# Layer-0 schedule: the last group of 32 chunks split into two groups of 16, with the finishing of blocks rearranged around it

A Trainium2 kernel in raw Bass, reviewed for correctness before it was run.

## The reference

~~~python
import numpy as np
import jax
import jax.numpy as jnp
def _softmax(x, axis=-1):
    return jax.nn.softmax(x, axis=axis)
def _gelu(x):
    return jax.nn.gelu(x, approximate=True)
def _silu(x):
    return jax.nn.silu(x)
def _sigmoid(x):
    return jax.nn.sigmoid(x)
def _layernorm(x, axis=-1, eps=1e-05):
    m = jnp.mean(x, axis=axis, keepdims=True)
    v = jnp.var(x, axis=axis, keepdims=True)
    return (x - m) / jnp.sqrt(v + eps)
def _scatter_add(tgt, idx, src, axis=0):
    return tgt.at[idx].add(src)
def _segment_sum(src, seg, n):
    return jax.ops.segment_sum(src, seg, n)
kernel_name = 'mk_gnn_preln_d2_gnn_r8_1e8d78'
def setup_inputs(seed: int=0):
    np.random.seed(seed)
    _w = jnp.asarray
    def _rec_inputs():
        import jax
        import jax.numpy as jnp
        _gk = jax.random.key(seed)
        x = -0.0001126 + 1 * jax.random.normal(jax.random.fold_in(_gk, 1), (3750, 256), jnp.float32)
        src = jax.random.randint(jax.random.fold_in(_gk, 2), (120000,), 0, 3750, jnp.int32)
        dst = jnp.minimum((3750 * jax.random.uniform(jax.random.fold_in(_gk, 3), (120000,)) ** 2.0).astype(jnp.int32), 29999)
        _o = jnp.argsort(dst, stable=True)
        src = src[_o]
        dst = dst[_o]
        edge_type_8 = jax.random.randint(jax.random.fold_in(_gk, 12), (120000,), 0, 8, jnp.int32)
        return (x, src, dst, edge_type_8)
    x, src, dst, edge_type_8 = _rec_inputs()
    def _L0_gnn_setup():
        import jax, jax.numpy as jnp
        import numpy as np
        N_NODES = 3750
        N_EDGES = 60000
        IN_FEAT = 256
        OUT_FEAT = 256
        N_RELS = 8
        N_HEADS = 4
        HEAD_DIM = OUT_FEAT // N_HEADS
        LEAKY_SLOPE = 0.2
        key = jax.random.key(seed)
        ks = jax.random.split(key, 8)
        inputs = jax.random.normal(ks[0], (N_NODES, IN_FEAT), dtype=jnp.float32)
        conv_weights = jax.random.normal(ks[1], (N_RELS, N_HEADS, IN_FEAT, HEAD_DIM), dtype=jnp.float32) * (1.0 / np.sqrt(IN_FEAT))
        attn_l = jax.random.normal(ks[2], (N_RELS, N_HEADS, HEAD_DIM), dtype=jnp.float32) * 0.1
        attn_r = jax.random.normal(ks[3], (N_RELS, N_HEADS, HEAD_DIM), dtype=jnp.float32) * 0.1
        h_bias = jax.random.normal(ks[4], (OUT_FEAT,), dtype=jnp.float32) * 0.02
        edge_src = jax.random.randint(ks[5], (N_EDGES,), 0, N_NODES, dtype=jnp.int32)
        edge_dst = jax.random.randint(ks[6], (N_EDGES,), 0, N_NODES, dtype=jnp.int32)
        edge_type = jax.random.randint(ks[7], (N_EDGES,), 0, N_RELS, dtype=jnp.int32)
        return {'inputs': inputs, 'conv_weights': conv_weights, 'attn_l': attn_l, 'attn_r': attn_r, 'h_bias': h_bias, 'edge_src': edge_src, 'edge_dst': edge_dst, 'edge_type': edge_type}
    _L0_gnn_all = _L0_gnn_setup()
    _L0_gnn_in = {k: v for k, v in _L0_gnn_all.items() if k in ('conv_weights', 'attn_l', 'attn_r', 'h_bias')}
    del _L0_gnn_all
    def _L1_gnn_setup():
        import jax, jax.numpy as jnp
        import numpy as np
        N_NODES = 2500
        N_EDGES = 80000
        D = 256
        N_RELS = 8
        N_BASES = 4
        LN_EPS = 1e-05
        key = jax.random.key(seed)
        ks = jax.random.split(key, 8)
        node_feats = jax.random.normal(ks[0], (N_NODES, D), dtype=jnp.float32)
        src = jax.random.randint(ks[1], (N_EDGES,), 0, N_NODES, dtype=jnp.int32)
        dst = jax.random.randint(ks[2], (N_EDGES,), 0, N_NODES, dtype=jnp.int32)
        edge_types = jax.random.randint(ks[3], (N_EDGES,), 0, N_RELS, dtype=jnp.int32)
        basis = jax.random.normal(ks[4], (N_BASES, D, D), dtype=jnp.float32) * (1.0 / np.sqrt(D))
        comp = jax.random.normal(ks[5], (N_RELS, N_BASES), dtype=jnp.float32) * (1.0 / np.sqrt(N_BASES))
        loop_w = jax.random.normal(ks[6], (D, D), dtype=jnp.float32) * (1.0 / np.sqrt(D))
        h_bias = jnp.zeros((D,), dtype=jnp.float32)
        ln_gamma = jnp.ones((D,), dtype=jnp.float32)
        ln_beta = jnp.zeros((D,), dtype=jnp.float32)
        return {'node_feats': node_feats, 'src': src, 'dst': dst, 'edge_types': edge_types, 'basis': basis, 'comp': comp, 'loop_w': loop_w, 'h_bias': h_bias, 'ln_gamma': ln_gamma, 'ln_beta': ln_beta}
    _L1_gnn_all = _L1_gnn_setup()
    _L1_gnn_in = {k: v for k, v in _L1_gnn_all.items() if k in ('basis', 'comp', 'loop_w', 'h_bias', 'ln_gamma', 'ln_beta')}
    del _L1_gnn_all
    return {'x': x, 'src': src, 'dst': dst, 'edge_type_8': edge_type_8, 'L0_gnn_conv_weights': _L0_gnn_in['conv_weights'], 'L0_gnn_attn_l': _L0_gnn_in['attn_l'], 'L0_gnn_attn_r': _L0_gnn_in['attn_r'], 'L0_gnn_h_bias': _L0_gnn_in['h_bias'], 'L1_gnn_basis': _L1_gnn_in['basis'], 'L1_gnn_comp': _L1_gnn_in['comp'], 'L1_gnn_loop_w': _L1_gnn_in['loop_w'], 'L1_gnn_h_bias': _L1_gnn_in['h_bias'], 'L1_gnn_ln_gamma': _L1_gnn_in['ln_gamma'], 'L1_gnn_ln_beta': _L1_gnn_in['ln_beta']}
def reference(x, src, dst, edge_type_8, L0_gnn_conv_weights, L0_gnn_attn_l, L0_gnn_attn_r, L0_gnn_h_bias, L1_gnn_basis, L1_gnn_comp, L1_gnn_loop_w, L1_gnn_h_bias, L1_gnn_ln_gamma, L1_gnn_ln_beta):
    import jax
    import jax.numpy as jnp
    def _L0_gnn_ref(inputs, conv_weights, attn_l, attn_r, h_bias, edge_src, edge_dst, edge_type):
        import jax, jax.numpy as jnp
        import numpy as np
        N_NODES = 3750
        N_EDGES = 60000
        IN_FEAT = 256
        OUT_FEAT = 256
        N_RELS = 8
        N_HEADS = 4
        HEAD_DIM = OUT_FEAT // N_HEADS
        LEAKY_SLOPE = 0.2
        feat_all = jnp.einsum('ni,rhid->rnhd', inputs, conv_weights)
        feat_src_e = feat_all[edge_type, edge_src]
        feat_dst_e = feat_all[edge_type, edge_dst]
        el = jnp.sum(feat_src_e * attn_l[edge_type], axis=-1)
        er = jnp.sum(feat_dst_e * attn_r[edge_type], axis=-1)
        e = jax.nn.leaky_relu(el + er, negative_slope=LEAKY_SLOPE)
        m = jax.ops.segment_max(e, edge_dst, num_segments=N_NODES)
        ex = jnp.exp(e - m[edge_dst])
        denom = jax.ops.segment_sum(ex, edge_dst, num_segments=N_NODES)
        alpha = ex / denom[edge_dst]
        h = jax.ops.segment_sum(alpha[..., None] * feat_src_e, edge_dst, num_segments=N_NODES)
        h = h.reshape(N_NODES, OUT_FEAT) + h_bias
        return h
    def _L1_gnn_ref(node_feats, src, dst, edge_types, basis, comp, loop_w, h_bias, ln_gamma, ln_beta):
        import jax, jax.numpy as jnp
        import numpy as np
        N_NODES = 2500
        N_EDGES = 80000
        D = 256
        N_RELS = 8
        N_BASES = 4
        LN_EPS = 1e-05
        W = jnp.einsum('rb,bio->rio', comp, basis)
        h_all = jnp.einsum('ni,rio->nro', node_feats, W)
        msgs = h_all[src, edge_types]
        agg = jax.ops.segment_sum(msgs, dst, num_segments=node_feats.shape[0])
        rgcn_out = agg + node_feats @ loop_w + h_bias
        h = jax.nn.gelu(rgcn_out + node_feats, approximate=False)
        mu = jnp.mean(h, axis=-1, keepdims=True)
        var = jnp.mean(jnp.square(h - mu), axis=-1, keepdims=True)
        return (h - mu) * jax.lax.rsqrt(var + LN_EPS) * ln_gamma + ln_beta
    h = jnp.maximum(_layernorm(x, axis=-1), 0.0)
    x = x + _L0_gnn_ref(h, L0_gnn_conv_weights, L0_gnn_attn_l, L0_gnn_attn_r, L0_gnn_h_bias, src, dst, edge_type_8)
    h = jnp.maximum(_layernorm(x, axis=-1), 0.0)
    x = x + _L1_gnn_ref(h, src, dst, edge_type_8, L1_gnn_basis, L1_gnn_comp, L1_gnn_loop_w, L1_gnn_h_bias, L1_gnn_ln_gamma, L1_gnn_ln_beta)
    return x
_drawn_inputs = setup_inputs
def setup_inputs(seed=0):
    import zlib
    import numpy as np
    out = dict(_drawn_inputs(seed))
    spreads = {'L1_gnn_h_bias': (0.0, 0.455), 'L1_gnn_ln_gamma': (1.0, 0.2), 'L1_gnn_ln_beta': (0.0, 0.1)}
    factors = {'L0_gnn_h_bias': 2.68}
    for name, (base, spread) in spreads.items():
        noise = np.random.default_rng([zlib.crc32(name.encode()), seed]).standard_normal(out[name].shape)
        drawn = base * np.exp(spread * noise) if base else spread * noise
        out[name] = jnp.asarray(drawn.astype(out[name].dtype))
    for name, factor in factors.items():
        out[name] = (out[name] * factor).astype(out[name].dtype)
    return out
~~~

## The kernel before

This version passed the check below.

Parts that the change does not touch are left out, as marked.

~~~python
from contextlib import ExitStack
import concourse.bass as bass
import numpy as np
from concourse import mybir
N, E, D, NREL, NH, HD = 3750, 120000, 256, 8, 4, 64
NB = 30
TAIL = N - (NB - 1) * 128
PAIRS = (E + NB * 255) // 256
CH = 2 * PAIRS
G = 32
KT = -(-CH // 128)
PAD = KT * 128 - CH
GROUPS = [(PAD, G - PAD)] + [(k, G) for k in range(G, KT * 128, G)]
SLOTS = E // 128 + NB
TWOS = (SLOTS - NB) // 2 * 2
END1 = G + TWOS
GROUPS1 = [(k, min(G, END1 - k)) for k in range(0, END1, G)]
UNITS = [(k, 1) for k in range(G - (SLOTS - TWOS), G)] + [(k, 2) for k in range(G, END1, 2)]
ENT = 2 * NB + 3
ENDS = [(3 * i, 3 * i + 3, 3 * i + 4, 3 * i + 5, 3 * i + 6) for i in range(8)] + [
    (24, 26, 27, 28, 29), (26, 27, 29, 29, None), (27, NB, 30, None, None)]
ER, EC = 125, 960
PARTS = (slice(0, 112), slice(112, ER))
EP = E + 128
ROW0 = D + NH
WIDE = NREL * (ROW0 + NH)
CW = 424
FAR = 1048576.0
NEG = -1e30
CUT = 1e31
BIG = float(2.0**100)
F32, I32, BF16, FR = mybir.dt.float32, mybir.dt.int32, mybir.dt.bfloat16, mybir.dt.float32r
UPPER = -4096
ND = 5
CUTS = 15
SIGNS = 21
TURN = 25
EASED = 15
ALU = mybir.AluOpType
ACT = mybir.ActivationFunctionType
AX = mybir.AxisListType.X
VE, SE, SYE = mybir.EngineType.DVE, mybir.EngineType.Activation, mybir.EngineType.SP
def program(nc, x, src, dst, et, w0, al, ar, hb0, basis, comp, loopw, hb1, gam, bet, out):
    tab0 = nc.dram_tensor("tab0", [NB * 128 * NREL, ROW0], F32).ap()
    tab1 = nc.dram_tensor("tab1", [NB * 128 * NREL, D], F32).ap()
    w1d = nc.dram_tensor("w1d", [128, 2, 2048], F32).ap()
    xn = nc.dram_tensor("xn", [NB, 128, D], F32).ap()
    tab1p = tab1.rearrange("(q r) f -> q (r f)", r=NREL)
    sdst = nc.dram_tensor("sdst", [EP, 1], F32).ap()
    skey = nc.dram_tensor("skey", [EP, 1], F32).ap()
    okey = nc.dram_tensor("okey", [E], F32).ap()
    place = nc.dram_tensor("place", [N, 1], F32).ap()
    dlt = nc.dram_tensor("dlt", [KT * 128, 128], BF16).ap()
    typ = nc.dram_tensor("typ", [KT * 128, 128], BF16).ap()
    qd = nc.dram_tensor("qd", [KT * 128, 127], F32).ap()
    maskd = nc.dram_tensor("maskd", [6, KT, 4, 4, G], F32).ap()
    rtot = nc.dram_tensor("rtot", [ER], F32).ap()
    ctx = ExitStack()
    with ctx:
        def sb(name, shape, dt=F32):
            return ctx.enter_context(nc.sbuf_tensor(name, shape, dt))
        def sem(name):
            return ctx.enter_context(nc.semaphore(name))
        def over(name, shape, dt, at):
            return nc.alloc_sbuf_tensor_at(name, shape, dt, offset=at)[tuple(slice(None) for _ in shape)]
        X = sb("X", [128, NB, D])
        acc_at = nc.sbuf_base
        x_at = acc_at - 4 * NB * D
        ACC = sb("ACC", [128, NB * ROW0])
        z_at = nc.sbuf_base
        Z = sb("Z", [128, 2 * G * ROW0])
        FE = Z.rearrange("p (s k f) -> p s k f", s=2, f=ROW0)
        STF = Z[:, 0:2 * NREL * ROW0].rearrange("p (s n) -> p s n", s=2)
        ST = Z[:, 0:2 * NREL * ROW0].rearrange("p (s r f) -> p s r f", s=2, f=ROW0)
        z0 = 2 * NREL * ROW0
        W0 = Z[:, z0:z0 + 4096].rearrange("p (c n) -> p c n", c=2)
        BAS = Z[:, z0 + 4096:z0 + 6144].rearrange("p (c b o) -> p c b o", c=2, b=4)
        PRD = Z[:, z0 + 6144:z0 + 8192]
        oh_at = nc.sbuf_base
        OHZ = sb("OHZ", [128, 2 * G * 128])
        OH = OHZ.rearrange("p (s k d) -> p s k d", s=2, d=128)
        ERB = ACC[:, 6656:6656 + NB * 32]
        DLB = OHZ[:, G * 128:].bitcast(BF16).rearrange("p (s k e) -> p s k e", s=2, e=128)
        ALR = (OHZ[:, 4800:6848], Z[:, z0 + 4096:z0 + 6144])
        DN, SN, TN, KN, JN = (OHZ[0:ER, EC * i:EC * (i + 1)] for i in range(5))
        TK = OHZ[:, 4800:5824].rearrange("p (t e) -> p t e", e=128)
        TL = OHZ[:, 5824:6848].rearrange("p (t e) -> p t e", e=128)
        H = OHZ[:, 6848:7360].rearrange("p (s f) -> p s f", s=2)
        MR = OHZ[0:48, 7360:7872].rearrange("p (g h k) -> p g h k", g=4, h=4)
# ... lines 90 to 92 left out
        DL = sb("DL", [128, KT * 128], BF16)
        KI = sb("KI", [128, KT * 128], I32)
        td_at = nc.sbuf_base
        TD = sb("TD", [128, KT, 128])
        TY = TD[:, :, :].rearrange("p t e -> p (t e)").bitcast(BF16).rearrange("p (s c) -> p s c", s=2)
        iob = sb("iob", [128, 128])
        IDX = sb("IDX", [128, 130])
# ... lines 100 to 108 left out
        WH = over("wh0", [128, 2, WIDE], FR, acc_at)
        WX = over("wx0", [128, 2, WIDE], FR, z_at + 4 * z0 + 32768)
        HX = over("hx0", [128, 2, 2, 256], FR, acc_at + 8 * WIDE)
        W1 = over("w1", [128, 2, 2048], F32, x_at)
        ST1 = over("st1", [128, 4, 512], F32, x_at + 16384)
        XB = over("xb", [128, 2, D], F32, x_at + 24576)
        HT = over("ht", [128, 2, 128], F32, x_at + 26624)
        LWS = over("lws", [128, 2, D], F32, x_at + 27648)
        HB0 = over("hb0s", [128, D], F32, x_at + 29696)
        HB1 = over("hb1s", [1, D], F32, wex_at)
        HXA = over("hxa", [128, 2, ND, 256], FR, dl_at)
        ELB = sb("ELB", [128, ND, 32])
        MT = ACC[:, 5632:7680]
# ... lines 122 to 153 left out
        ERM = sb("ERM", [128, 1024])
        TLB = ERM[:, 0:512].bitcast(BF16).rearrange("p (t e) -> p t e", e=128)
        TYB = ERM[:, 512:1024].bitcast(BF16).rearrange("p (t e) -> p t e", e=128)
        ERG = sb("ERG", [128, G // 2, 96], BF16)
        TI = OHZ[:, 1920:2944].bitcast(I32).rearrange("p (t e) -> p t e", e=128)
# ... lines 159 to 165 left out
        TDF = TD[:, :, :].rearrange("p t e -> p (t e)")
# ... lines 167 to 170 left out
        EV = sb("EV", [128, G * 4])
        E2 = sb("E2", [128, G * 4])
        QQ = sb("QQ", [128, 129])
        FBW = sb("FBW", [128, 2, 128])
        FW, BW = FBW[:, 0, :], FBW[:, 1, :]
        MXZ = sb("MXZ", [128, 2, 128])
        MX, ZR = MXZ[:, 0, :], MXZ[:, 1, :]
        EX = sb("EX", [128, 128])
        HTL = HT, FBW, MXZ
        PK = sb("PK", [128, 2])
        RV = sb("RV", [1, 2, 128])
        MK = sb("MK", [1, 6, 128])
        MA = sb("MA", [128, 6, KT])
        MB = sb("MB", [128, 4, KT])
        MC = sb("MC", [128, 2, KT])
        sf = sb("sf", [1, 128])
        tb = sb("tb", [1, 128])
        CF = sb("CF", [1, 2, 128])
        CC = sb("CC", [128, 2])
# ... lines 190 to 201 left out
        PB = [ctx.enter_context(nc.psum_tensor(f"PB{i}", [128, 512], F32)) for i in range(8)]
# ... lines 203 to 205 left out
        def sort_if_needed(e):
# ... lines 207 to 225 left out
            def piece(i, second):
# ... lines 227 to 249 left out
                if second:
                    link(e.tensor_tensor(pos, cnt, rank, ALU.add))
                    link(e.tensor_copy(qn[:, 1:2], pos))
                    at = bass.IndirectOffsetOnAxis(ap=qn[:, 1:2], axis=0)
                    e.indirect_dma_start(sdst, at, dcf, None).then_inc(q_p[second], 16)
                    e.indirect_dma_start(skey, at, key, None).then_inc(q_p[second], 16)
                    hold(q_p[second], (i + 1) * 32)
                hold(q_s[second], (i + 1) * 16)
# ... lines 258 to 326 left out
        d_fe = [[sem(f"d_fe{i}{j}") for j in range(4)] for i in range(2)]
        d_wj = sem("d_wj")
        d_out = sem("d_out")
        d_rows = sem("d_rows")
        NG = len(GROUPS)
        full = (NB - 1) * 128
        XS = ((0, 2), (2, 6), (6, 14), (14, 22), (22, NB - 1))
        NORMS = [(0, 2), (2, 3), (3, 6)] + [(a, a + 3) for a in range(6, NB, 3)]
        NPAIR = CH // 2
        NUNIT = len(UNITS)
        FIN = len(NORMS) + 1
        VISITS = KT // 2
        def x_of(k):
            return next((i for i, (a, b) in enumerate(XS) if k < b), len(XS))
        def norm_of(b):
            return next(i for i, (a, c) in enumerate(NORMS) if b < c) + 1
        def hx_of(b, i):
            return HXA[:, i, b, :] if b < ND else HX[:, i, b % 2, :]
        def product_no(b, j):
            if b < ND:
                return 4 * b + j + 1 if j < 4 else 4 * ND + b + 1
            return 5 * b + j + 1
        def reuses_hx(b):
            return b >= ND + 2
        def pair_no(g, q):
            return (GROUPS[g][0] - PAD) // 2 + q
        def units_before(k):
            return sum(a < k for a, n in UNITS)
# ... lines 355 to 357 left out
        def quarters(g):
            return -(-GROUPS[g][1] // 8)
        def batch_no(g, c):
            return sum(quarters(i) for i in range(g)) + c // 8
        def halves(g):
            return 2 if GROUPS[g][1] > 4 else 1
        def scored(g, half):
            return sum(halves(i) for i in range(g)) + half + 1
        def all_scored(g):
            return scored(g, halves(g) - 1)
        def mask_loads(g):
            return 1 if GROUPS[g][1] == G else 4
        def added_in_turn(g):
            return 0 if GROUPS[g][1] <= 8 else 9 if g == NG - 1 else 4
        def cuts(g):
            return 5, 8, 11
        def early(g):
            return 6 if 0 < g < NG - 2 else 4
        def landed(layer, g, k):
            if layer == 0:
                return d_fe[g % 2][0], sum(16 * GROUPS[i][1] for i in range(g % 2, g + 1, 2))
            before = sum(16 * GROUPS[i][1] for i in range(g % 2, NG, 2)) if k == 0 else 0
            return d_fe[g % 2][k], before + sum(16 * (part(i, c) == k) for i in range(g % 2, g + 1, 2) for c in range(GROUPS1[i][1])
                                               if not absent(GROUPS1[i][0] + c))
        def part(g, c):
            return c // 4 if g == len(GROUPS1) - 1 else c // 8
        def absent(k):
            return k < UNITS[0][0]
        def rows0(g):
            return FE[:, g % 2, 0:GROUPS[g][1], :]
        def rows1(g, k):
            return FE[:, g % 2, k, 0:D]
        def added_by(g):
            return NPAIR + units_before(GROUPS1[g][0] + GROUPS1[g][1])
        def finished_in(g):
            return g - 4
        def product_of(r, j):
            return 5 * NB + (5 * r if r < finished_in(NG - 1) else 4 * r + finished_in(NG - 1)) + j + 1
        def own_product(r):
            return product_of(r, 4) if r < finished_in(NG - 1) else product_of(NB, 0) + r - finished_in(NG - 1)
        def moved(r, j):
            return 3 * NB + 4 * r + j + 1
        LATE = finished_in(NG - 1)
        def flip_bank(r):
            return PB[4 if r >= LATE else 1]
        def quarter_bank(r, j):
            return PB[2 + j % 2 if r >= LATE else (0, 6, 7, 1)[j]]
        def own_bank(r):
            return PB[2 + r - LATE if r >= LATE else 0]
        def flipped(r):
            return HTL[max(r - LATE, 0)]
        def block_rows(e, engine, r, t):
            if r == NB - 1:
                return t[full:full + min(128, t.shape[0] - full)]
            at = nc.values_load_multi_w_load_instructions(
                nbi[0:1, r:r + 1], engines=[engine], min_val=0, max_val=(NB - 2) * 128, skip_runtime_bounds_check_because=
                "the table of ranks holds the numbers of blocks 0 to NB - 2, times 128")[1]
            return t[bass.ds(at[0], 128)]
        class Order:
            def __init__(self, own):
# ... lines 418 to 441 left out
        def by_chunk(t):
            return t.rearrange("(t p) -> p t", p=128)
        ctx.enter_context(nc.allow_non_contiguous_dma(reason="columns of at most 125 words"))
        block = ctx.enter_context(nc.Block())
        @block.sync
        def _(sp):
# ... lines 448 to 553 left out
            load_types(1)
            def load_block(r):
                if r > 1:
                    sp.wait_ge(s_h, NB + r - 1)
                    sp.wait_ge(d_xn[r % 2], 16 * (r // 2))
                t = block_rows(sp, SYE, r, x)
                sp.dma_start(XB[0:t.shape[0], r % 2, :], t).then_inc(d_xb[r % 2], 16)
            def store_block(r):
                sp.wait_ge(s_xn, r + 1)
                sp.dma_start(xn[r], XB[:, r % 2, :]).then_inc(d_xn[r % 2], 16)
            def store_table(r):
                t = block_rows(sp, SYE, r, tab1p)
                for j in range(4):
# ... lines 567 to 579 left out
            sp.wait_ge(s_prm, 1)
            load_block(0)
            load_block(1)
            for g in range(NG):
                if g + 1 < NG:
# ... lines 585 to 588 left out
                if g + 2 < NG:
                    sp.wait_ge(s_sc, all_scored(g))
                    load_targets(g + 2)
                    sp.wait_ge(s_ty, all_scored(g))
                    load_types(g + 2)
                r = finished_in(g)
                if 0 <= r < LATE:
                    store_block(r)
                    load_block(r + 2)
                    store_table(r)
            sp.wait_ge(s_fx, NG)
            for i, t in ((2, gam), (3, bet)):
                sp.dma_start(rows[:, i, :], t.rearrange("(o n) -> o n", o=1).to_broadcast([128, D])).then_inc(d_rows, 16)
            store_block(LATE)
            load_block(LATE + 2)
            store_block(LATE + 1)
            store_table(LATE)
            store_block(LATE + 2)
            store_table(LATE + 1)
            store_table(LATE + 2)
            for i in range(2):
                sp.wait_ge(d_xn[i], 16 * NB // 2)
            for j in range(4):
                sp.wait_ge(d_st[j], 16 * NB)
            sp.wait_ge(s_own, NB)
            for b in range(0, NB, 5):
                sp.dma_start(X[:, b:b + 5, :], xn[b:b + 5].rearrange("b p f -> p b f")).then_inc(d_back, 16)
            for b in range(NB):
                t = block_rows(sp, SYE, b, out)
                sp.wait_ge(s_pl, b + 1)
                sp.dma_start(t, X[0:t.shape[0], b, :]).then_inc(d_out, 16)
            sp.wait_ge(d_out, NB * 16)
        @block.gpsimd
        def _(pool):
# ... lines 623 to 635 left out
            pool.iota(key16[:, :], [[32, 4], [1, 4]], base=0, channel_multiplier=0,
                      allow_small_or_imprecise_dtypes=True).then_inc(*o.of())
            pool.iota(kid[:, :], [[128, KT]], base=0, channel_multiplier=1,
                      allow_small_or_imprecise_dtypes=True).then_inc(*o.of())
            pool.wait_ge(*o.last())
            pool.affine_select(out=ident[:, :], in_=ident[:, :], compare_op=ALU.not_equal, fill=1.0,
                               base=0, pattern=[[-1, 128]], channel_multiplier=1).then_inc(*o.of(s_const))
            pool.affine_select(out=MX[:, :], in_=MX[:, :], compare_op=ALU.not_equal, fill=1.0,
                               base=-127, pattern=[[-1, 128]], channel_multiplier=1).then_inc(*o.of())
            pool.affine_select(out=ZR[:, :], in_=ZR[:, :], compare_op=ALU.not_equal, fill=1.0,
                               base=127, pattern=[[-1, 128]], channel_multiplier=1).then_inc(*o.of(s_const))
            for j in range(4):
# ... lines 648 to 681 left out
            for t in range(KT):
                at = bass.IndirectOffsetOnAxis(ap=offi[:, t:t + 1], axis=0)
                pool.indirect_dma_start(TD[:, t, :], None, sdst, at).then_inc(d_off, 16)
                pool.indirect_dma_start(TK[:, t, :], None, skey, at).then_inc(d_off, 16)
            pool.wait_ge(d_off, 16 * 2 * KT)
            relation_weights(1, range(7, NREL))
            def fetch(layer, g, tab, width):
                k0, n = (GROUPS, GROUPS1)[layer][g]
                for k in range(n):
# ... lines 691 to 707 left out
                    to = FE[:, g % 2, k, 0:width] if layer else rows0(g)[:, k, :]
                    pool.indirect_dma_start(to, None, tab, at).then_inc(d_fe[g % 2][part(g, k) * layer], 16)
            pool.wait_ge(s_mm, 5 * NB)
            pool.wait_ge(s_ev, 3 * NB)
# ... lines 712 to 719 left out
            for t in range(KT):
                at = bass.IndirectOffsetOnAxis(ap=offi1[:, t:t + 1], axis=0)
                pool.indirect_dma_start(TD[:, t, :], None, sdst, at).then_inc(d_off, 16)
                pool.indirect_dma_start(ERM[:, 128 * t:128 * t + 128], None, skey, at).then_inc(d_off, 16)
            pool.wait_ge(d_off, 16 * 4 * KT)
            pool.tensor_tensor(TD[:, :, :], TD[:, :, :], lo1[:, :].unsqueeze(2).to_broadcast([128, KT, 128]),
# ... lines 726 to 732 left out
        def _(dv):
# ... lines 734 to 737 left out
            dv.tensor_copy(idb[:, :], ident[:, :]).then_inc(*o.of())
            dv.tensor_copy(pid[:, 0:1], kid[:, 0:1]).then_inc(*o.of())
            dv.wait_ge(*o.last())
            dv.tensor_scalar(pid[:, 1:2], pid[:, 0:1], 28, 2, ALU.bitwise_and, ALU.logical_shift_right).then_inc(*o.of())
# ... lines 742 to 924 left out
            def edge_counts():
# ... lines 926 to 928 left out
                dv.memset(MK[0:1, 0, 0:1], -1.0).then_inc(*o.of(s_minus))
                i = MA[:, 0, :].bitcast(I32)
                dv.wait_ge(*o.last())
                dv.tensor_copy(i, kid[:, :]).then_inc(*o.of())
                dv.wait_ge(*o.last())
                dv.tensor_scalar(i, i, G - 1, None, ALU.bitwise_and).then_inc(*o.of())
                dv.wait_ge(*o.last())
                dv.tensor_copy(MA[:, 1, :], i).then_inc(*o.of())
                dv.wait_ge(*o.last())
                dv.tensor_scalar(MC[:, 0, :], MA[:, 1, :], 0.0, None, ALU.is_gt).then_inc(*o.of())
                dv.wait_ge(*o.last(2))
                dv.tensor_scalar(MC[:, 1, :], MA[:, 1, :], G - 1.0, None, ALU.is_lt).then_inc(*o.of())
                dv.wait_ge(*o.last(2))
                dv.tensor_scalar(inc[:, :], io30[:, :], 128.0, -0.5, ALU.mult, ALU.add).then_inc(*o.of(s_key))
                yield
                for i in range(4):
                    dv.wait_ge(d_e[i], 16 if i == 2 else 32)
                dv.wait_ge(*o.last(2))
                dv.scalar_tensor_tensor(KN, SN.bitcast(I32), 8.0, TN.bitcast(I32), ALU.mult, ALU.add).then_inc(*o.of(s_key))
                dv.wait_ge(*o.last(2))
                dv.tensor_copy(JN, DN.bitcast(I32)).then_inc(*o.of(s_key))
                dv.wait_ge(*o.last(2))
                dv.tensor_scalar(SN[0:1, 0:128], iob[0:1, :], 233.0, None, ALU.mult).then_inc(*o.of(s_pad))
                dv.wait_ge(*o.last(2))
                dv.memset(SN[0:1, 128:256], FAR).then_inc(*o.of(s_pad))
# ... lines 954 to 972 left out
                dv.wait_ge(*o.last())
                dv.memset(stt[:, NB:NB + 1], float(E)).then_inc(*o.of())
                dv.tensor_reduce(vio[:, :], PB[5][0:1, 286:288], AX, ALU.add).then_inc(*o.of())
                dv.wait_ge(*o.last())
# ... lines 977 to 986 left out
                dv.wait_ge(*o.last())
                dv.tensor_tensor_scan(inc[:, :], nch[:, :], zer[:, :], float(PAD), ALU.add, ALU.add).then_inc(*o.of())
                dv.wait_ge(*o.last())
                dv.tensor_tensor(bse[:, :], inc[:, :], nch[:, :], ALU.subtract).then_inc(*o.of())
                dv.wait_ge(*o.last())
                dv.scalar_tensor_tensor(bse[:, :], bse[:, :], -128.0, rst[:, :], ALU.mult, ALU.add).then_inc(*o.of())
                kb = kid[:, :].unsqueeze(2).to_broadcast([128, KT, NB])
                def over_chunks(t):
                    return t[:, :].unsqueeze(1).to_broadcast([128, KT, NB])
# ... lines 996 to 1010 left out
                dv.wait_ge(*o.last())
                dv.scalar_tensor_tensor(off[:, :], kid[:, :], 128.0, off[:, :], ALU.mult, ALU.add).then_inc(*o.of())
                dv.wait_ge(*o.last())
                dv.tensor_scalar(lo[:, :], kid[:, :], float(PAD), FAR, ALU.is_lt, ALU.mult).then_inc(*o.of())
                dv.wait_ge(*o.last())
                dv.tensor_tensor(off[:, :], off[:, :], lo[:, :], ALU.add).then_inc(*o.of())
                dv.wait_ge(*o.last())
                dv.tensor_scalar(off[:, :], off[:, :], float(E), None, ALU.min).then_inc(*o.of())
                dv.wait_ge(*o.last())
                dv.tensor_copy(offi[:, :], off[:, :]).then_inc(*o.of(s_off))
# ... lines 1021 to 1024 left out
                dv.wait_ge(*o.last())
                dv.tensor_scalar(bkc[:, :], bk[:, :], float(NB - 1), None, ALU.min).then_inc(*o.of(s_bkc))
                yield
                dv.wait_ge(s_bt, 1)
                dv.tensor_copy(bkt[:, :], PB[5][0:KT, 256:384]).then_inc(*o.of())
                dv.wait_ge(*o.last())
                dv.tensor_scalar(b260[:, :], bkt[:, 0:128:2], float(ROW0), None, ALU.mult).then_inc(*o.of())
                dv.wait_ge(*o.last())
                dv.tensor_scalar(b32[:, :], PB[5][0:KT, 384:512:2], 32.0, None, ALU.mult).then_inc(*o.of(s_blk))
                yield from units_first()
            def masks():
# ... lines 1036 to 1054 left out
                dv.wait_ge(*o.last())
                dv.tensor_tensor(ga, gr, MC[:, 0, :], ALU.mult).then_inc(*o.of())
                dv.wait_ge(s_nx, 1)
                dv.wait_ge(*o.last())
                dv.tensor_tensor(gb, dl, cn, ALU.mult).then_inc(*o.of())
                dv.wait_ge(*o.last())
                dv.tensor_tensor(gb, gb, MC[:, 1, :], ALU.mult).then_inc(*o.of())
                dv.wait_ge(*o.last())
                dv.tensor_scalar(MA[:, 0:2, :], MA[:, 0:2, :], 1.0, CUT, ALU.subtract, ALU.mult).then_inc(*o.of())
# ... lines 1064 to 1172 left out
            def onehot0(g, c):
# ... lines 1174 to 1177 left out
                dv.tensor_tensor(OH[:, 0, c:c + w, :], DL[:, k0 + c:k0 + c + w].unsqueeze(2).to_broadcast([128, w, 128]),
                                 (iob[:, :] if c and g == NG - 1 else lanes).unsqueeze(1).to_broadcast([128, w, 128]), ALU.is_equal).then_inc(*o.of(s_oh))
            def scale_rows(g, c):
                s, n = g % 2, GROUPS[g][1]
# ... lines 1182 to 1187 left out
            def attend(g):
# ... lines 1189 to 1220 left out
                L, B = RV[:, 0, 0:R], RV[:, 1, 0:R]
# ... lines 1222 to 1314 left out
            for g in range(NG):
                k0, n = GROUPS[g]
                q0 = pair_no(g, 0)
                begun, before = (added_in_turn(g - 1), GROUPS[g - 1][1] // 2) if g else (0, 0)
                steps = attend(g)
                next(steps)
                next(steps)
                cut = cuts(g)
                for q in range(begun, min(cut[0], before)):
                    add(q0 - before + q, ROW0, 0)
                next(steps)
                for q in range(cut[0], min(cut[1], before)):
                    add(q0 - before + q, ROW0, 0)
                next(steps)
                for q in range(cut[1], min(cut[2], before)):
                    add(q0 - before + q, ROW0, 0)
                next(steps, None)
                scale_rows(g, 0)
                for q in range(cut[2], before):
                    add(q0 - before + q, ROW0, 0)
                if g:
                    rescale(g)
                norm = finish(finished_in(g)) if finished_in(g) >= 0 else iter(())
                if g + 1 < NG:
                    next(norm, None)
                for c in range(8, n, 8):
                    if g == NG - 1:
                        onehot0(g, c)
                    scale_rows(g, c)
                    if c == 8 or g == NG - 1:
                        for q in range(3 * (c // 8 - 1), 3 * (c // 8)):
                            add(q0 + q, ROW0, 0)
                    elif c == 16:
                        add(q0 + 3, ROW0, 0)
                    if c == 8 and g + 1 < NG:
                        next(norm, None)
                if g + 1 < NG:
                    types(g + 1)
                if g + 1 < NG:
                    for c in range(8, n, 8):
                        onehot0(g, c)
                    onehot0(g + 1, 0)
                    load_places(g + 1)
            next(norm, None)
            for q in range(added_in_turn(NG - 1), GROUPS[NG - 1][1] // 2):
                add(pair_no(NG - 1, q), ROW0, 0)
                if q == added_in_turn(NG - 1):
                    next(norm, None)
            for r in range(LATE + 1, NB):
                for _ in finish(r):
                    pass
            for i in range(2):
                dv.wait_ge(s_pt, VISITS + i + 1)
                dv.tensor_copy(KI[:, 512 * i:512 * i + 512], PB[6 + i][:, :]).then_inc(*o.of(s_ki))
            def onehot(g):
                k0, n = GROUPS1[g]
                if g >= 2:
                    dv.wait_ge(s_pair, NPAIR + units_before(k0 - G))
                dv.tensor_tensor(OH[:, g % 2, 0:n, :], DL[:, k0:k0 + n].unsqueeze(2).to_broadcast([128, n, 128]),
                                 lanes.unsqueeze(1).to_broadcast([128, n, 128]), ALU.is_equal).then_inc(*o.of(s_o1))
            dv.wait_ge(d_rows, 2 * 16)
# ... lines 1376 to 1426 left out
        def _(ac):
# ... lines 1428 to 1505 left out
            def turned(g):
                d = DLB[:, g % 2, 0:GROUPS[g][1], :].rearrange("p k e -> p (k e)")
                ac.wait_ge(d_dlb[g % 2], 16 * (g // 2 + 1))
                ac.activation(d, d, ACT.Abs, bias=kid[:, 0:1], scale=-1.0).then_inc(*o.of())
                ac.wait_ge(*o.last())
                ac.activation(d, d, ACT.Relu, bias=ones[:, 0:1], scale=-1.0).then_inc(*o.of())
            def stage(g):
# ... lines 1513 to 1519 left out
                for q in range(n // 2):
                    ac.activation(ERG[:, q, :].rearrange("p (i r) -> p i r", i=3), ER3[:, :, bass.ds(at[q], 32)],
                                  ACT.Copy).then_inc(*o.of(s_eg if q == n // 2 - 1 else None))
            def move_quarter(r, j):
                ac.wait_ge(s_mm, product_of(r, j))
                if r:
                    ac.wait_ge(d_st[j], 16 * r)
                ac.activation(ST1[:, j, :], quarter_bank(r, j)[:, :], ACT.Copy).then_inc(*o.of(s_ev))
            def move_own(r):
                ac.wait_ge(s_mm, own_product(r))
                ac.activation(ACC[:, ROW0 * r:ROW0 * r + D], own_bank(r)[:, 0:D], ACT.Copy).then_inc(*o.of(s_own))
            def normed(r):
                root(r, r + 1, FIN + r)
                ac.wait_ge(s_nm, FIN + r)
                if r:
                    ac.wait_ge(s_tr, NB + r)
                ac.activation(H0[:, 1, :], XB[:, r % 2, :], ACT.Relu, bias=nmr[:, r:r + 1], scale=rs[:, r:r + 1]).then_inc(*o.of(s_h))
            def move_flipped(r):
                ac.wait_ge(s_tr, NB + r + 1)
                ac.activation(flipped(r)[:, :, :].rearrange("p c n -> p (c n)"), flip_bank(r)[:, 0:256], ACT.Copy).then_inc(*o.of(s_ht))
# ... lines 1540 to 1549 left out
            for g in range(NG):
                k0, n = GROUPS[g]
                R = 4 * n
                if g + 1 < NG:
                    turned(g + 1)
                r = finished_in(g - 1)
                if r >= 0:
                    for j in range(4):
                        move_quarter(r, j)
                    move_own(r)
                if g + 1 < NG:
                    stage(g + 1)
                ac.wait_ge(s_z, g + 1)
                ac.activation(fe, fz, ACT.Exp).then_inc(*o.of(s_fx))
                ac.wait_ge(s_zr, g + 1)
                ac.activation(EX[0:R, :], ZR[0:R, :], ACT.Exp).then_inc(*o.of(s_xr))
                r = finished_in(g)
                if r >= 0:
                    normed(r)
                    move_flipped(r)
            for r in range(LATE, NB):
                move_quarter(r, 0)
                if r + 1 < NB:
                    normed(r + 1)
                move_quarter(r, 1)
                move_quarter(r, 2)
                if r + 1 < NB:
                    move_flipped(r + 1)
                move_quarter(r, 3)
            ac.wait_ge(s_oh, batch_no(NG - 1, G))
            for i in range(2):
                ac.wait_ge(s_pt, VISITS + i + 3)
                ac.activation(DL[:, 512 * i:512 * i + 512], PB[i][:, :], ACT.Copy).then_inc(*o.of(s_kt))
            for r in range(LATE, NB):
                move_own(r)
            ac.activation(dn4[:, 0, 0:1], ones[:, 0:1], ACT.Gelu).then_inc(*o.of())
            for i, (first, end, ready, at, then) in enumerate(ENDS):
                ac.wait_ge(s_add, added_by(ready))
                for r in range(first, end):
# ... lines 1589 to 1592 left out
        def _(pe):
# ... lines 1594 to 1600 left out
            def product(upper, lower, to, parts):
                for i, hx in enumerate((upper, lower)):
                    for c in range(2):
                        for u in range(2 - i):
                            last = pe.matmul(to, hx[:, 128 * c:128 * c + 128], parts[u](c),
                                             start=(i == 0 and c == 0 and u == 0), stop=(i == 1 and c == 1))
                last.then_inc(s_mm, 1)
            def columns(b, j):
                if b == 0:
                    pe.wait_ge(s_wh, 2 * j + 2)
                    pe.wait_ge(s_wx, 2 * j + 2)
                if b == ND and j == 0:
                    pe.wait_ge(s_wh, 11)
                    pe.wait_ge(s_wx, 11)
                if j == 0:
                    pe.wait_ge(s_hi, b + 1)
                    pe.wait_ge(s_lo, b + 1)
                if b and j == 0:
                    pe.wait_ge(s_e0, b)
                elif j == 4:
# ... lines 1621 to 1707 left out
            def select(g):
# ... lines 1709 to 1717 left out
                last.then_inc(s_es, 1)
            def late(g, a, b):
                for q in range(a, min(b, GROUPS[g][1] // 2)) if g >= 0 else ():
                    if q % 4 == 0:
# ... lines 1722 to 1725 left out
            def flip_block(r):
# ... lines 1727 to 1731 left out
                pe.transpose(to[:, 128:256], H0[:, 1, 128:256], ident[:, :]).then_inc(s_tr, 1)
            def block_products(r):
                pe.wait_ge(s_ht, r + 1)
                if r == 0:
# ... lines 1736 to 1749 left out
            def own_product_of(r):
                h, to = flipped(r), own_bank(r)
                pe.wait_ge(s_ev, moved(r, 0) if r < LATE else moved(NB - 1, 3))
                pe.matmul(to[:, 0:D], ones[0:1, :], HB1[:, :], start=True, stop=False)
                for c in range(2):
# ... lines 1755 to 1780 left out
            for g in range(NG):
                k0, n = GROUPS[g]
                R = 4 * n
                pe.wait_ge(s_e2, g + 1)
                pe.transpose(PB[4][0:R, 0:128], E2[:, 0:R], ident[:, :]).then_inc(s_et, 1)
                late(g - 1, early(g - 1), 8)
                pe.wait_ge(s_pk, g + 1)
                pe.transpose(PB[5][0:1, 0:R], PK[0:R, 0:1], ident[0:R, 0:R])
                pe.transpose(PB[5][0:1, 128:128 + R], PK[0:R, 1:2], ident[0:R, 0:R]).then_inc(s_row, 1)
                late(g - 1, 8, 9)
                pe.wait_ge(s_cf, g + 1)
                pe.matmul(PB[4][0:R, 256:257], CF[:, 0, 0:R], ones[0:1, 0:1], start=True, stop=True)
                pe.matmul(PB[4][0:R, 257:258], CF[:, 1, 0:R], ones[0:1, 0:1], start=True, stop=True).then_inc(s_cc, 1)
                late(g - 1, 9, 13)
                pe.wait_ge(s_xr, g + 1)
                pe.transpose(PB[5][:, 256:256 + R], EX[0:R, :], ident[0:R, 0:R]).then_inc(s_wt, 1)
                if g:
                    pe.wait_ge(s_fm1, g)
                    pe.matmul(PB[4][:, 400:404], OH[0:1, 0, 0, :], fm, start=True, stop=True).then_inc(s_ff, 1)
                late(g - 1, 13, 16)
                if g + 1 < NG:
                    scores(g + 1, 0)
                late(g, 0, 3)
                if g + 1 < NG and halves(g + 1) > 1:
                    scores(g + 1, 1)
                late(g, 3, 4)
                r = finished_in(g)
                if 0 <= r < LATE:
                    flip_block(r)
                    block_products(r)
                if g + 1 < NG:
                    select(g + 1)
                if 0 <= r < LATE:
                    own_product_of(r)
                    pe.wait_ge(s_own, r + 1)
                if g + 1 < NG:
                    late(g, 4, early(g))
            late(NG - 1, 4, 14)
            flip_block(LATE)
            late(NG - 1, 14, 16)
            block_products(LATE)
            block_products(LATE + 1)
            block_products(LATE + 2)
            pe.wait_ge(s_loc, 4)
            pe.wait_ge(s_add, NPAIR)
            turn_back(lambda t: ERM[:, 128 * t:128 * t + 128], (PB[6], PB[7]))
            turn_back(lambda t: TD[:, t, :], (PB[0], PB[1]))
            for r in range(LATE, NB):
                own_product_of(r)
            pe.wait_ge(s_ki, 2)
            pe.wait_ge(s_kt, VISITS + 2)
            pe.wait_ge(s_own, NB)
            for g in range(len(GROUPS1)):
                pe.wait_ge(s_o1, g + 1)
                for u in units_of(g):
# ... lines 1836 to 1839 left out
_INS = ['x', 'src', 'dst', 'edge_type_8', 'L0_gnn_conv_weights', 'L0_gnn_attn_l', 'L0_gnn_attn_r', 'L0_gnn_h_bias',
        'L1_gnn_basis', 'L1_gnn_comp', 'L1_gnn_loop_w', 'L1_gnn_h_bias', 'L1_gnn_ln_gamma', 'L1_gnn_ln_beta']
def kernel(**inputs):
# ... lines 1843 to 1846 left out
    for name in _INS:
# ... lines 1848 to 1852 left out
        args.append(nc.dram_tensor(f"in_{name}", a.shape, mybir.dt.from_np(a.dtype), kind="ExternalInput").ap())
    o = nc.dram_tensor("out_0", (N, D), F32, kind="ExternalOutput").ap()
# ... lines 1855 to 1858 left out
~~~

## The change

The last attention group of layer 0 is cut into two groups of 16 chunks, so the work left after the final softmax is shorter and one more block finishes inside the group loop. `LATE` becomes a constant, `NB - 2`, so only two blocks remain after the loop instead of three. The segment masks `MC` get an extra cut at `CUT0`, because the carry rows must now stop at a boundary that is not a multiple of `G`. Counts of adds, finishes and stores on every engine are adapted to the new list of groups.

~~~diff
--- before.py
+++ after.py
@@ -9,9 +9,10 @@
 CH = 2 * PAIRS
 G = 32
 KT = -(-CH // 128)
 PAD = KT * 128 - CH
-GROUPS = [(PAD, G - PAD)] + [(k, G) for k in range(G, KT * 128, G)]
+CUT0 = KT * 128 - G // 2
+GROUPS = [(PAD, G - PAD)] + [(k, G) for k in range(G, KT * 128 - G, G)] + [(CUT0 - G // 2, G // 2), (CUT0, G // 2)]
 SLOTS = E // 128 + NB
 TWOS = (SLOTS - NB) // 2 * 2
 END1 = G + TWOS
 GROUPS1 = [(k, min(G, END1 - k)) for k in range(0, END1, G)]
@@ -335,8 +336,9 @@
         NPAIR = CH // 2
         NUNIT = len(UNITS)
         FIN = len(NORMS) + 1
         VISITS = KT // 2
+        LATE = NB - 2
         def x_of(k):
             return next((i for i, (a, b) in enumerate(XS) if k < b), len(XS))
         def norm_of(b):
             return next(i for i, (a, c) in enumerate(NORMS) if b < c) + 1
@@ -367,9 +369,9 @@
             return scored(g, halves(g) - 1)
         def mask_loads(g):
             return 1 if GROUPS[g][1] == G else 4
         def added_in_turn(g):
-            return 0 if GROUPS[g][1] <= 8 else 9 if g == NG - 1 else 4
+            return 0 if GROUPS[g][1] <= 8 else 3 if g == NG - 1 else 4
         def cuts(g):
             return 5, 8, 11
         def early(g):
             return 6 if 0 < g < NG - 2 else 4
@@ -389,16 +391,15 @@
             return FE[:, g % 2, k, 0:D]
         def added_by(g):
             return NPAIR + units_before(GROUPS1[g][0] + GROUPS1[g][1])
         def finished_in(g):
-            return g - 4
+            return g - 4 if g < LATE + 4 else -1
         def product_of(r, j):
-            return 5 * NB + (5 * r if r < finished_in(NG - 1) else 4 * r + finished_in(NG - 1)) + j + 1
+            return 5 * NB + (5 * r if r < LATE else 4 * r + LATE) + j + 1
         def own_product(r):
-            return product_of(r, 4) if r < finished_in(NG - 1) else product_of(NB, 0) + r - finished_in(NG - 1)
+            return product_of(r, 4) if r < LATE else product_of(NB, 0) + r - LATE
         def moved(r, j):
             return 3 * NB + 4 * r + j + 1
-        LATE = finished_in(NG - 1)
         def flip_bank(r):
             return PB[4 if r >= LATE else 1]
         def quarter_bank(r, j):
             return PB[2 + j % 2 if r >= LATE else (0, 6, 7, 1)[j]]
@@ -599,14 +600,11 @@
             sp.wait_ge(s_fx, NG)
             for i, t in ((2, gam), (3, bet)):
                 sp.dma_start(rows[:, i, :], t.rearrange("(o n) -> o n", o=1).to_broadcast([128, D])).then_inc(d_rows, 16)
             store_block(LATE)
-            load_block(LATE + 2)
             store_block(LATE + 1)
             store_table(LATE)
-            store_block(LATE + 2)
             store_table(LATE + 1)
-            store_table(LATE + 2)
             for i in range(2):
                 sp.wait_ge(d_xn[i], 16 * NB // 2)
             for j in range(4):
                 sp.wait_ge(d_st[j], 16 * NB)
@@ -937,8 +935,11 @@
                 dv.wait_ge(*o.last())
                 dv.tensor_scalar(MC[:, 0, :], MA[:, 1, :], 0.0, None, ALU.is_gt).then_inc(*o.of())
                 dv.wait_ge(*o.last(2))
                 dv.tensor_scalar(MC[:, 1, :], MA[:, 1, :], G - 1.0, None, ALU.is_lt).then_inc(*o.of())
+                for i, at in ((0, CUT0), (1, CUT0 - 1)):
+                    dv.wait_ge(*o.last(2))
+                    dv.scalar_tensor_tensor(MC[:, i, :], kid[:, :], float(at), MC[:, i, :], ALU.not_equal, ALU.mult).then_inc(*o.of())
                 dv.wait_ge(*o.last(2))
                 dv.tensor_scalar(inc[:, :], io30[:, :], 128.0, -0.5, ALU.mult, ALU.add).then_inc(*o.of(s_key))
                 yield
                 for i in range(4):
@@ -1334,10 +1335,9 @@
                     add(q0 - before + q, ROW0, 0)
                 if g:
                     rescale(g)
                 norm = finish(finished_in(g)) if finished_in(g) >= 0 else iter(())
-                if g + 1 < NG:
-                    next(norm, None)
+                next(norm, None)
                 for c in range(8, n, 8):
                     if g == NG - 1:
                         onehot0(g, c)
                     scale_rows(g, c)
@@ -1345,23 +1345,20 @@
                         for q in range(3 * (c // 8 - 1), 3 * (c // 8)):
                             add(q0 + q, ROW0, 0)
                     elif c == 16:
                         add(q0 + 3, ROW0, 0)
-                    if c == 8 and g + 1 < NG:
+                    if c == 8:
                         next(norm, None)
                 if g + 1 < NG:
                     types(g + 1)
                 if g + 1 < NG:
                     for c in range(8, n, 8):
                         onehot0(g, c)
                     onehot0(g + 1, 0)
                     load_places(g + 1)
-            next(norm, None)
             for q in range(added_in_turn(NG - 1), GROUPS[NG - 1][1] // 2):
                 add(pair_no(NG - 1, q), ROW0, 0)
-                if q == added_in_turn(NG - 1):
-                    next(norm, None)
-            for r in range(LATE + 1, NB):
+            for r in range(LATE, NB):
                 for _ in finish(r):
                     pass
             for i in range(2):
                 dv.wait_ge(s_pt, VISITS + i + 1)
@@ -1566,8 +1563,10 @@
                 r = finished_in(g)
                 if r >= 0:
                     normed(r)
                     move_flipped(r)
+            normed(LATE)
+            move_flipped(LATE)
             for r in range(LATE, NB):
                 move_quarter(r, 0)
                 if r + 1 < NB:
                     normed(r + 1)
@@ -1814,14 +1813,12 @@
                     own_product_of(r)
                     pe.wait_ge(s_own, r + 1)
                 if g + 1 < NG:
                     late(g, 4, early(g))
-            late(NG - 1, 4, 14)
+            late(NG - 1, 4, 16)
             flip_block(LATE)
-            late(NG - 1, 14, 16)
             block_products(LATE)
             block_products(LATE + 1)
-            block_products(LATE + 2)
             pe.wait_ge(s_loc, 4)
             pe.wait_ge(s_add, NPAIR)
             turn_back(lambda t: ERM[:, 128 * t:128 * t + 128], (PB[6], PB[7]))
             turn_back(lambda t: TD[:, t, :], (PB[0], PB[1]))
~~~

## The check

The check is the build for the chip, then a run in the instruction-level simulator with its race detector on. The run must end, and the outputs must be finite and agree with the reference within bounds. The ways it can end:

A. it passes
B. a data race: two accesses to the same memory (SBUF, PSUM or DRAM) that nothing orders, a PSUM bank conflict among them
C. a semaphore race: a wait that different increments can meet, or an increment or clear that is not ordered with a wait and can change what the wait sees
D. deadlock or hang: instructions wait on each other for ever, whether the build finds the cycle, the simulator stops, or the run times out
E. NaN or inf turns up in an output or on the way
F. wrong values: finite, but they differ from the reference by more than the check allows
G. a read of memory that was never written or still holds another tile's data, or an access out of bounds
H. the build refuses the kernel: no space, an operand or instruction that the hardware rules do not allow, or a check of the builder such as low-precision accumulation
I. the chip stops the program with an error

## The review, before the run

**Constants.** `PAIRS` = 498, `CH` = 996, `KT` = 8, `PAD` = 28 and `CUT0` = 1008. The groups are now (28,4), thirty of 32 at 32 to 960, then (992,16) and (1008,16). So `NG` = 33 and `LATE` = 28. The pairs are 2 + 480 + 8 + 8 = 498 = `NPAIR`, so the list covers every chunk.

**Masks.** `MC[:, 0]` is cleared at chunk 1008 and `MC[:, 1]` at 1007, which are the right ends of the new boundary. `kid` holds 128t + p exactly. On the first trip `o.last(2)` covers the write of `MC[:, 0]`, and on the second the write of `MC[:, 1]`. The readers come much later, in `masks()`. Safe.

**Finishing.** Blocks 0 to 27 finish in groups 4 to 31, and 28 and 29 after the loop. If blocks 0 to 28 are ranked by ascending size, 28 blocks end by about 28 + 28·996/29 = 990, below 992. The adds of group 30 are complete before `finish(27)`. A group of 16 still reaches `c == 8`, so the second `next(norm, None)` runs.

**SP, ACT and product numbers.**
- `load_block(29)` now comes from r = 27 in the loop; both late blocks are stored after it.
- `product_of(28, 0)` = 150 + 112 + 28 + 1 = 291, directly after 28·5 products.
- `own_product(28)` = 299, directly after the eight late quarters.
- ACT moves block 27 in iteration 32 and then calls `normed(LATE)`.
- PE waits `s_own` 28 before it leaves iteration 31, so PB[0], PB[1], PB[6] and PB[7] are free again.

**PE pairs.** `early(31)` = 4. Pairs 0 to 3 of group 31 are issued in iteration 31, and 4 to 7 in iteration 32. `late(NG - 1, 4, 16)` is clipped to 8. PE issues all 498 pairs.

**DVE adds, the least trusted place.** `added_in_turn(g)` must equal the adds made inside the `c` loop of the same trip.
- Full group: `c == 8` gives three and `elif c == 16: add(q0 + 3, ROW0, 0)` gives the fourth. The function returns 4. Correct.
- Last group, 32: n = 16, so c is only 8 and three adds are made. The function returns 3. Correct.
- Group 31: n = 16 and it is not the last. `range(8, 16, 8)` yields only 8, so three adds are made (q = 0, 1, 2). The `elif c == 16` trip does not exist. The function still returns 4.

In iteration 32, `begun` is therefore 4 and the first leftover add is q = 4. Pair 3 of group 31, number 485, is never added by anyone. Layer 0 makes 497 adds, not 498.

**Consequence.** The code for `add` is not shown, but `added_by` and `pe.wait_ge(s_add, NPAIR)` both count one `s_add` per pair. The count is one short from pair 486 on.

PE may stop inside iteration 32, in `late(g - 1, early(g - 1), 8)`. If it rotates three banks there, pair 7 waits for `s_add` 487. That now needs q = 5, which DVE adds only after the third `next(steps)`. That step presumably waits for `s_row`, which PE issues after this same `late`.

If there are more banks, PE passes that point and stops at `pe.wait_ge(s_add, NPAIR)`, with 497 of 498. DVE then waits for `s_pt` from `turn_back`, which stands behind that wait, so no layer-1 add can fill the gap. Both routes are a hang. The lost contribution would also make values wrong, but the run does not get that far.

**Not closed.** The body of `scores(g, half)` for a group of 16 and the four partial mask loads at offset 16 are not shown. `halves`, `scored` and `mask_loads` are written per group.

Chances: A 4%, B 3%, C 1%, D 84%, E 1%, F 4%, G 1%, H 2%, I 0%.

Forecast: D

## The result

The version deadlocked.

~~~text
DeadlockException: Deadlock detected!
simulate(): machine quiescent with 45 timeline(s) still parked — deadlock:
  core 0 I-17245: parked on SemWait { wait: SyncWait { sync_type: semaphore, id: 154, ant_name: Some("s_es"), wait_mode: sem_ge_imm, wait_value: Some(33), wait_reg: None }, receive_overhead_ns: 7 }
  core 0 I-17247: parked on DeviceAcquire { device: Engine { engine: DVE, component: WAIT_STAGE }, role: OTHER, parts: DeviceParts { mask: 65535, mode: 0 } }
  core 0 I-17249: parked on DeviceAcquire { device: Engine { engine: DVE, component: WAIT_STAGE }, role: OTHER, parts: DeviceParts { mask: 65535, mode: 0 } }
  core 0 I-17251: parked on DeviceAcquire { device: Engine { engine: DVE, component: WAIT_STAGE }, role: OTHER, parts: DeviceParts { mask: 65535, mode: 0 } }
  core 0 I-17253: parked on DeviceAcquire { device: Engine { engine: DVE, component: WAIT_STAGE }, role: OTHER, parts: DeviceParts { mask: 65535, mode: 0 } }
  core 0 I-17255: parked on DeviceAcquire { device: Engine { engine: DVE, component: WAIT_STAGE }, role: OTHER, parts: DeviceParts { mask: 65535, mode: 0 } }
  core 0 I-26889: parked on SemWait { wait: SyncWait { sync_type: semaphore, id: 128, ant_name: Some("s_mm"), wait_mode: sem_ge_imm, wait_value: Some(288), wait_reg: None }, receive_overhead_ns: 4 }
  core 0 I-32705: parked on DeviceAcquire { device: Engine { engine: PE, component: WAIT_STAGE }, role: OTHER, parts: DeviceParts { mask: 65535, mode: 0 } }
  core 0 I-32705: parked on SemWait { wait: SyncWait { sync_type: semaphore, id: 175, ant_name: Some("s_add"), wait_mode: sem_ge_imm, wait_value: Some(486), wait_reg: None }, receive_overhead_ns: 29 }
  core 0 I-32706: parked on DeviceAcquire { device: Engine { engine: PE, component: WAIT_STAGE }, role: OTHER, parts: DeviceParts { mask: 65535, mode: 0 } }
  core 0 I-32707: parked on DeviceAcquire { device: Engine { engine: PE, component: WAIT_STAGE }, role: OTHER, parts: DeviceParts { mask: 65535, mode: 0 } }
  core 0 I-32708: parked on DeviceAcquire { device: Engine { engine: PE, component: WAIT_STAGE }, role: OTHER, parts: DeviceParts { mask: 65535, mode: 0 } }
  core 0 I-32710: parked on DeviceAcquire { device: Engine { engine: PE, component: WAIT_STAGE }, role: OTHER, parts: DeviceParts { mask: 65535, mode: 0 } }
  core 0 I-32711: parked on DeviceAcquire { device: Engine { engine: PE, component: WAIT_STAGE }, role: OTHER, parts: DeviceParts { mask: 65535, mode: 0 } }
  core 0 I-32712: parked on DeviceAcquire { device: Engine { engine: PE, component: WAIT_STAGE }, role: OTHER, parts: DeviceParts { mask: 65535, mode: 0 } }
[cut]
~~~

## The repair

A later version passed the same check. Against the failing version:

~~~diff
--- before.py
+++ after.py
@@ -1342,18 +1342,20 @@
                         onehot0(g, c)
                     scale_rows(g, c)
                     if c == 8 or g == NG - 1:
                         for q in range(3 * (c // 8 - 1), 3 * (c // 8)):
                             add(q0 + q, ROW0, 0)
                     elif c == 16:
                         add(q0 + 3, ROW0, 0)
                     if c == 8:
                         next(norm, None)
+                if n == G // 2 and g + 1 < NG:
+                    add(q0 + 3, ROW0, 0)
                 if g + 1 < NG:
                     types(g + 1)
                 if g + 1 < NG:
                     for c in range(8, n, 8):
                         onehot0(g, c)
                     onehot0(g + 1, 0)
                     load_places(g + 1)
             for q in range(added_in_turn(NG - 1), GROUPS[NG - 1][1] // 2):
                 add(pair_no(NG - 1, q), ROW0, 0)
@@ -1569,19 +1571,19 @@
             for r in range(LATE, NB):
                 move_quarter(r, 0)
                 if r + 1 < NB:
                     normed(r + 1)
                 move_quarter(r, 1)
                 move_quarter(r, 2)
                 if r + 1 < NB:
                     move_flipped(r + 1)
                 move_quarter(r, 3)
-            ac.wait_ge(s_oh, batch_no(NG - 1, G))
+            ac.wait_ge(s_oh, batch_no(NG - 1, G // 2))
             for i in range(2):
                 ac.wait_ge(s_pt, VISITS + i + 3)
                 ac.activation(DL[:, 512 * i:512 * i + 512], PB[i][:, :], ACT.Copy).then_inc(*o.of(s_kt))
             for r in range(LATE, NB):
                 move_own(r)
             ac.activation(dn4[:, 0, 0:1], ones[:, 0:1], ACT.Gelu).then_inc(*o.of())
             for i, (first, end, ready, at, then) in enumerate(ENDS):
                 ac.wait_ge(s_add, added_by(ready))
                 for r in range(first, end):
~~~

## Which parts matter

Each of these was run through the same check:

- only the part of the repair at lines 1351 to 1351 (from `if g + 1 < NG:`) of the failing version: deadlocked, as before
- only the part of the repair at lines 1578 to 1578 (from `ac.wait_ge(s_oh, batch_no(NG - 1, G))`) of the failing version: deadlocked, as before

## Why

**The first fault: one add is missing.** `added_in_turn(g)` states how many pairs DVE adds inside trip g's own `c` loop, and trip g + 1 starts its leftovers from that number.

Group 31 is the new (992, 16). It has n = 16 and is not the last group, so `range(8, n, 8)` yields only c = 8. That trip adds q = 0, 1, 2. The fourth add, `elif c == 16: add(q0 + 3, ROW0, 0)`, needs a c that no longer occurs. The function still returns 4, so trip 32 begins at q = 4. Pair `pair_no(31, 3)` = (992 − 28)/2 + 3 = 485 is added by nobody. Its add should bring `s_add` to 486.

**How the message comes about.** ACT's wait for `s_mm` 288 locates PE. `product_of(27, 2)` = 150 + 135 + 3 = 288, so ACT is in trip 32 at `move_quarter(27, 2)`, with product 287 done. Product 288 belongs to `block_products(27)` in PE's trip 31.

In PE's code order, trip 31 reads `late(g, 3, 4)` (pair 485), `flip_block(27)`, `block_products(27)`, `select(32)`. PE is parked on `s_add` 486 before product 288. The third quarter goes to PB[7] (`(0, 6, 7, 1)[j]`), so the wait most likely guards that bank against the unread pair. The lines holding it are left out.

In DVE's code order, the add of q = 3 should stand in trip 31, before `attend(32)` in trip 32. DVE has passed that place without the add. A wait for `s_es` 33 is parked, numbered beside instructions queued on DVE. `select` raises `s_es` once per group, so 33 is `select(32)`, which PE issues after `block_products(27)`.

PE therefore waits for an add that DVE has skipped. DVE waits for a selection that PE issues only after that wait. DVE's next add, q = 4 in trip 32, lies behind its own wait.

**The second fault: a wait above the final count.** ACT's `ac.wait_ge(s_oh, batch_no(NG - 1, G))` meant "all one-hot batches" while the last group had 32 chunks.
- Before: 1 + 30·4 + 4 = 125, equal to all the calls of `onehot0`.
- After: 1 + 30·4 + 2 + 4 = 127, while the calls number 1 + 120 + 2 + 2 = 125 (group 0's one call must stand in the lines left out).

The wait can never be met. ACT would not reach the copies that raise `s_kt` or the late `move_own`, and PE waits for both before layer 1. In the printed run ACT stopped earlier, so the message does not show this fault.

**The repair.** Each part alone still deadlocked, so both are needed.
- The added `if n == G // 2 and g + 1 < NG: add(q0 + 3, ROW0, 0)` holds only for g = 31. It restores pair 485 in the trip that `added_in_turn` credits.
- `batch_no(NG - 1, G // 2)` is 123 + 2 = 125, the true total. ACT still overwrites `DL` only after the last counted `onehot0`.

Both are cures and neither weakens an ordering. Returning 3 for group 31 instead would move the add into trip 32, behind the parked `s_es` wait, so it should deadlock as well (not run).

**Not settled.** The messages of the two partial runs are not printed, so that the first-part-only run stops at `s_oh` 127 rests on the arithmetic. The constants, the masks and the `LATE` changes are untouched by the repair and present in the passing version.

## On a chip

It would hang on a chip too: PE asks for an `s_add` count that DVE, without the missing add, reaches only behind its own wait on PE, and ACT asks for an `s_oh` count of 127 where 125 increments exist. The Trainium skill's "Debugging Trainium Hangs" page names an unsatisfiable set of semaphore waits as a usual cause of a kernel hang, which ends in a timeout.

## The review in hindsight

The forecast and the main cause were right. The deciding step was to count the adds of group 31 against `added_in_turn`: "`range(8, 16, 8)` yields only 8, so three adds are made", while the function returns 4. That named pair 485 as the one nobody adds.

The stopping point was wrong. The review offered "PE may stop inside iteration 32", with a wait for 487, or the `NPAIR` wait. The run stopped in PE's trip 31, at 486, inside `block_products(27)`. The lines with that wait are left out, so this could not be read directly.

The real gap is the second fault. The review passed the SP, ACT and product numbers and never evaluated `ac.wait_ge(s_oh, batch_no(NG - 1, G))`. That line, `batch_no` and `quarters` are all printed. Putting the new `GROUPS` into them gives 127 against 125 calls of `onehot0`. The line carries a literal `G` for the size of the last group, which the change had just made 16. A repair built from the review alone would still have deadlocked, as the first partial run shows.

## What to carry to other kernels

When a list of work items gets an item of a new size, run each helper that predicts a count against the loop it describes, once for every distinct size and position. Here a half-size group that was not last fell into the helper's final `else 4`, which describes a full group.
Then look for every unchanged line that assumes the old size of the last item, such as a full-size constant in a final wait, and compare its value with the total number of increments.
Do not stop at the first deadlock found: a second unsatisfiable wait can hide behind it, and here each repair alone still deadlocked.
